# A change to a kernel

A Trainium2 kernel in raw Bass. Each change is traced through the code before it is run; then its result is given, and at the end why.

## The inputs

From the reference program:

~~~python
kernel_name = 'mk_pixart_seq_d2_seqx_r4_3214d6'
~~~

The reference program's inputs, by name, type and shape:

~~~text
x: float32 [32, 128, 256]
cond_1024: float32 [32, 256]
ctx_1024: float32 [32, 128, 256]
mask_BxS2_bf0: bool [32, 128]
L0_xcond_ada_w: float32 [256, 1536]
L0_xcond_ada_b: float32 [1536]
L0_xcond_qkv_w: float32 [256, 768]
L0_xcond_qkv_b: float32 [768]
L0_xcond_sa_proj_w: float32 [256, 256]
L0_xcond_sa_proj_b: float32 [256]
L0_xcond_q_w: float32 [256, 256]
L0_xcond_q_b: float32 [256]
L0_xcond_kv_w: float32 [256, 512]
L0_xcond_kv_b: float32 [512]
L0_xcond_ca_proj_w: float32 [256, 256]
L0_xcond_ca_proj_b: float32 [256]
L0_xcond_fc1_w: float32 [256, 1024]
L0_xcond_fc1_b: float32 [1024]
L0_xcond_fc2_w: float32 [1024, 256]
L0_xcond_fc2_b: float32 [256]
L1_xcond_ln1_w: float32 [512, 256]
L1_xcond_ln1_b: float32 [512]
L1_xcond_ln2_w: float32 [512, 256]
L1_xcond_ln2_b: float32 [512]
L1_xcond_ln3_w: float32 [512, 256]
L1_xcond_ln3_b: float32 [512]
L1_xcond_qkv_w: float32 [768, 256]
L1_xcond_sa_out_w: float32 [256, 256]
L1_xcond_q_w: float32 [256, 256]
L1_xcond_k_w: float32 [256, 256]
L1_xcond_v_w: float32 [256, 256]
L1_xcond_ca_out_w: float32 [256, 256]
L1_xcond_ffn_w1: float32 [1024, 256]
L1_xcond_ffn_b1: float32 [1024]
L1_xcond_ffn_w2: float32 [256, 1024]
L1_xcond_ffn_b2: float32 [256]
~~~

## The kernel

This version passes the check below. Parts that the changes do not touch are left out, as marked.

~~~python
# ... lines 1 to 3 stand in the diff
from concourse import mybir
F32 = mybir.dt.float32
F32R = mybir.dt.float32r
BF16 = mybir.dt.bfloat16
U8 = mybir.dt.uint8
U32 = mybir.dt.uint32
ALU = mybir.AluOpType
ACT = mybir.ActivationFunctionType
AX = mybir.AxisListType
P = 128
B, N, D, H = 32, 128, 256, 16
HD = D // H
DF = 4 * D
CT = D // P
FT = DF // P
GB = 4
NG = B // GB
GN = GB * N
# ... lines 22 to 25 left out
SELF, CROSS = 0, 1
ROWS = 4
SLOTS = 4
VW = HD + 1
V_ROW = H * VW + HD - 1
W_QKV = 0
W_SA = W_QKV + CT * 3 * D
W_Q = W_SA + CT * D
W_KV = W_Q + CT * D
W_CA = W_KV + CT * 2 * D
W_F1 = W_CA + CT * D
W_F2 = W_F1 + CT * DF
W_ALL = W_F2 + FT * D
CHUNK = W_ALL // 4
HALF = GN // 2
HIDDEN = 2 * FT
# ... lines 42 to 44 left out
GROUPS = LAYERS * NG
# ... lines 46 to 50 left out
KEYS_LAG = 3
FIRST_STATS, FIRST_Z, FIRST_LNT = -13, -12, -11
AT_CTX = -6
AT_MASK = 13
MOD_AT = (-14, 9, 21)
UNIT_AT = {-6: ("k", SELF, 0), -4: ("q", SELF, 0), -2: ("k", SELF, 1), 0: ("q", SELF, 1), 2: ("v", SELF, 0), 4: ("v", SELF, 1),
           8: ("k", CROSS, 0), 10: ("v", CROSS, 0), 12: ("k", CROSS, 1), 14: ("q", CROSS, 0), 16: ("v", CROSS, 1),
           18: ("q", CROSS, 1)}
UNITS = list(UNIT_AT.values())
ROPED = [unit for unit in UNITS if unit[0] != "v"]
KEYS_AT = {step + KEYS_LAG: unit for step, unit in UNIT_AT.items() if unit[0] == "k"}
def mlp_order(half):
    u = [("up", f) for f in range(HID_SLOTS)]
    for f in range(FT):
        u.append(("down", f))
        if f + HID_SLOTS < FT:
            u.append(("up", f + HID_SLOTS))
    return [(kind, FT * half + f) for kind, f in u]
# ... lines 69 to 71 left out
for _step, _n in zip(range(MLP_FROM, MLP_FROM + 8), (2, 6, 6, 6, 5, 4, 2, 1)):
    MLP_AT[_step], _rest = _rest[:_n], _rest[_n:]
    for _kind, _u in MLP_AT[_step]:
        if _kind == "up":
            GELU_AT.setdefault(max(_step, MLP_FROM + 1), []).append(_u)
            HIDDEN_AT.setdefault(max(_step, MLP_FROM + 1), []).append(("split", _u))
        elif _u % FT == FT - 1:
            OUT_AT[_step] = (0, 1) if _u < FT else (2, 3)
# ... lines 80 to 85 stand in the diff
            (NG, 6): (1, W_CA, 2 * CHUNK), (NG, 18): (2, 2 * CHUNK, 3 * CHUNK), (NG + 1, 3): (3, 3 * CHUNK, 4 * CHUNK)}
PIECES = list(SPLIT_AT)
def batch_at(step, lag):
    for s, start in enumerate(START):
        b, r = divmod(step - start - lag, 2)
        if r == 0 and 0 <= b < GB:
            yield s, b
def round_at(step, lag):
    for s, start in enumerate(START):
# ... lines 95 to 118 left out
    earlier = [((step + d * PERIOD, place, d), st, m) for d in groups for step, place, st, m in bank
               if (step + d * PERIOD, place, d) < here]
    if not earlier:
        return None
    (_, _, d), stage, m = max(earlier)
    return d, stage, m
def build_blocks(nc, a, x_mid, gates_dram, out):
    ctx = ExitStack()
    with ctx:
        def sb(name, shape, dt=F32):
            return ctx.enter_context(nc.sbuf_tensor(name, shape, dt))
        def bank(name):
            return ctx.enter_context(nc.psum_tensor(name, [P, 512], F32))
        def sem(name):
            return ctx.enter_context(nc.semaphore(name))
# ... lines 134 to 142 left out
        bias_rows = sb("bias_rows", [P, 4, D])
# ... lines 144 to 146 left out
        bias_mod = sb("bias_mod", [P, 20])
# ... lines 148 to 150 left out
        cond = sb("cond", [P, CT, B])
        silu = sb("silu", [P, CT, B])
# ... lines 153 to 159 left out
        x_new = sb("x_new", [P, GB, D])
# ... lines 161 to 175 left out
        q_t = [sb(f"q_t{s}", [P, CT, GN]) for s in range(2)]
# ... lines 177 to 191 left out
        bias_v_wide = hid[:].rearrange("p a n -> p (a n)").rearrange("p (s t n) -> p s t n", s=2, t=CT)
# ... lines 193 to 199 left out
        stage = [k_t[0][:].rearrange("p t e n -> p (t e n)"),
# ... lines 201 to 203 left out
        ada = [xs[:].rearrange("p a b c -> p (a b c)")[:, 0:6 * D],
               side[:].rearrange("p a b c -> p (a b c)")[:, 0:6 * D]]
# ... lines 206 to 212 stand in the diff
        p_turn = bank("p_turn")
# ... lines 214 to 219 stand in the diff
        half_made = sem("half_made")
        silu_step = sem("silu_step")
        mod_full = sem("mod_full")
        mod_step = sem("mod_step")
        gates_made = sem("gates_made")
        ln_loaded = sem("ln_loaded")
# ... lines 226 to 233 left out
        gate_ff_loaded = sem("gate_ff_loaded")
        mask_loaded = sem("mask_loaded")
# ... lines 236 to 241 stand in the diff
        keys_low = sem("keys_low")
        keys_high = sem("keys_high")
# ... lines 244 to 253 left out
        queries_less = sem("queries_less")
        scored_t = sem("scored_t")
        exps_made = sem("exps_made")
        mixed = sem("mixed")
# ... lines 258 to 267 left out
        x_updated = sem("x_updated")
        up_full = sem("up_full")
# ... lines 270 to 276 left out
        w_loaded = [sem(f"w_loaded{c}") for c in range(4)]
        w_new = [sem(f"w_new{c}") for c in range(4)]
        x_loaded = [sem(f"x_loaded{b}") for b in range(GB)]
        mod_copied = [sem(f"mod_copied{k}") for k in range(3)]
# ... lines 281 to 299 left out
        def attended(eng, group, j):
            eng.wait_ge(x_updated if layer_of(group) == 0 else y_moved, group * 8 + j + 1)
        def unit_moved(eng, group, n):
            kind, s, half = UNITS[n]
# ... lines 304 to 306 left out
            elif layer_of(group) == 1:
                eng.wait_ge(raw_made, (group - NG) * len(ROPED) + ROPED.index(UNITS[n]) + 1)
            elif kind == "q":
# ... lines 310 to 312 left out
        def z_slot(k, b):
            return 3 if k == 0 and b % 2 else k
# ... lines 315 to 320 stand in the diff
                (ada[1], a["L0_xcond_ada_w"][P:2 * P]),
                (bias_mod[:], a["bias_mod"]),
                (gate_bias, a["gate_bias"].partition_broadcast(B)),
# ... lines 324 to 328 left out
                (bias_rows[:], a["bias_rows"].partition_broadcast(P)),
# ... lines 330 to 332 left out
            ):
                sp.dma_start(dst, src).then_inc(c_loaded, 16)
            def load_weights(layer, c, to, signal):
                for name, col, kt, width in WEIGHTS[layer][c]:
                    at = col - c * CHUNK
                    dst = to[c][:, at:at + kt * width].rearrange("p (t n) -> p t n", t=kt)
                    sp.dma_start(dst, a[name].rearrange("(t p) n -> p t n", p=P)).then_inc(signal[c], 16)
            def load_x(group, b):
                src, row = (a["x"], group * GN) if layer_of(group) == 0 else (x_mid, (group - NG) * GN)
                if layer_of(group) == 1:
                    sp.wait_ge(stored, 16 * (GATE_STORES + group - NG + 1))
                sp.dma_start(x_new[:, b, :], src[row + b * N:row + (b + 1) * N, :]).then_inc(x_loaded[b], 16)
            def load_ctx(group):
                col = group % NG * GN
# ... lines 347 to 351 left out
            def store_x(group):
                dst, row = (x_mid if layer_of(group) == 0 else out), group % NG * GN
# ... lines 354 to 356 left out
            def body():
                for t in STEPS:
                    for group, step in live(t):
# ... lines 360 to 368 left out
                        if layer_of(group) == 0 and step == -7:
                            if group == 0:
                                sp.wait_ge(gates_made, 1)
                                sp.dma_start(gates_dram.rearrange("g b c -> b g c"),
                                             gate_rows.rearrange("b (g c) -> b g c", g=2)).then_inc(stored, 16)
                                sp.wait_ge(stored, 16)
                            else:
                                sp.wait_ge(gated_sa, group * 4)
                            load_gate(0, gate_sa.rearrange("p b c -> p (b c)"), group, gate_sa_loaded)
                        if layer_of(group) == 0 and step == AT_MASK - PERIOD + 1:
                            if group:
                                sp.wait_ge(mask_made, group)
                            sp.dma_start(mask_u8[:].bitcast(U32), a["mask"][group * (GN // 4):(group + 1) * (GN // 4)]
                                         .partition_broadcast(P)).then_inc(mask_loaded, 16)
                        if layer_of(group) == 0 and step == 24:
                            if group == NG - 1:
                                sp.wait_ge(ctx_lo_made, NG + 1)
                            elif group:
                                sp.wait_ge(gated_ff, group * 4)
                            load_gate(1, gate_ff(group).rearrange("p b c -> p (b c)"), group, gate_ff_loaded)
                        if (group, step) in CHUNK_AT:
                            sp.wait_ge(scored_t, group * 32 + (16 if step < PERIOD else 32))
# ... lines 391 to 405 stand in the diff
        @block.tensor
        def _(pe):
            def product(dst, lhs, rhs, first, last, shared=False):
                pe.matmul(dst, lhs[1], rhs[0], start=first, stop=False, skip_group_check=shared)
                pe.matmul(dst, lhs[0], rhs[1], start=False, stop=False, skip_group_check=shared)
                return pe.matmul(dst, lhs[0], rhs[0], start=False, stop=last, skip_group_check=shared)
            def w(col, kt, stride, lo, width):
                c = col + kt * stride + lo
                return w_hi[:, c:c + width], w_lo[:, c:c + width]
            def bank_free(group, bank, stage, n):
# ... lines 416 to 418 left out
                d, stage, m = before
                if stage == "mix":
                    pe.wait_ge(mix_moved, (group + d) * 8 + m + 1)
                elif stage == "norm":
                    pe.wait_ge(ln_moved[m // GB], (group + d) * 4 + m % GB + 1)
# ... lines 424 to 433 left out
            def turn_z(group, k, b):
                pe.wait_ge(z_made[k], group * 4 + b + 1)
                bank_free(group, MIX_BANK, "norm", 4 * k + b)
                for c in range(CT):
                    mm = pe.transpose(p_mix[:, c * P:(c + 1) * P], z[:, z_slot(k, b), c * P:(c + 1) * P], ident[:])
                mm.then_inc(z_turned[k], 1)
            def first_units(group, unit):
                kind, s, half = unit
# ... lines 442 to 453 left out
            def make_unit(group, n):
                kind, s, half = UNITS[n]
# ... lines 456 to 464 left out
                col, stride, at = {("k", SELF): (W_QKV, 3 * D, D), ("q", SELF): (W_QKV, 3 * D, 0),
                                   ("v", SELF): (W_QKV, 3 * D, 2 * D), ("k", CROSS): (W_KV, 2 * D, 0),
                                   ("v", CROSS): (W_KV, 2 * D, D), ("q", CROSS): (W_Q, D, 0)}[kind, s]
                for part in range(2):
                    for c in range(CT):
# ... lines 470 to 475 left out
                        mm = product(p_unit[:, part * HALF:(part + 1) * HALF], lhs, rhs, c == 0, c == CT - 1)
                mm.then_inc(unit_full, 1)
            def rows(r):
                return slice(32 * r, 32 * r + 32)
            def scores(group, s, b, h):
                if b % 2 == 0 and h == 0:
                    half = b // 2
                    pe.wait_ge(keys_low, group * 4 + 2 * s + half + 1)
                    pe.wait_ge(keys_high, group * 4 + 2 * s + half + 1)
                    pe.wait_ge(queries_made, group * 4 + 2 * s + half + 1)
# ... lines 486 to 492 stand in the diff
                if masked:
                    if b == 0 and h == 0:
                        pe.wait_ge(mask_made, group + 1)
                    for r in (2 * h, 2 * h + 1):
                        mask = mask_row[rows(r), tokens].unsqueeze(1).broadcast_to([32, SLOTS, N])
                        pe.matmul(score[r % 2][:].rearrange("p (x n) -> p x n", x=SLOTS), ones_row[rows(r), :], mask,
                                  start=True, stop=False, skip_group_check=True)
                def products(t):
                    for r in (2 * h, 2 * h + 1):
                        mm = pe.matmul(score[r % 2][:, t * 2 * N:(t + 1) * 2 * N].rearrange("p (e n) -> p e n", e=2),
                                       q_t[s][rows(r), t, tokens], k_t[s][rows(r), t, :, tokens],
                                       start=not masked, stop=True, skip_group_check=masked)
                        if t == CT - 1:
                            mm.then_inc(scored, 1)
                return products
# ... lines 508 to 514 stand in the diff
                    t, e = divmod(x, 2)
                    for r in (2 * h, 2 * h + 1):
                        mm = pe.matmul(score_t[r % 2][:, x * N:(x + 1) * N], k_t[s][rows(r), t, e, tokens],
                                       q_less[rows(r), j % 2, t, e, :], start=True, stop=True)
                        if x == SLOTS - 1:
                            mm.then_inc(scored_t, 1)
# ... lines 521 to 535 left out
            def turn_max(group, j):
                pe.wait_ge(max_made, group * 32 + 4 * j + 4)
                bank_free(group, TURN_BANK, "max", j)
                for x in range(SLOTS):
                    mm = pe.transpose(p_turn[:, x * P:(x + 1) * P], neg_max[:, j % 2, x * P:(x + 1) * P], ident[:])
                mm.then_inc(max_turned, 1)
            def mix_values(group, s, b):
# ... lines 543 to 546 left out
                for x in range(SLOTS):
                    for r in range(ROWS):
                        at = VW * (4 * x + r)
                        mm = pe.matmul(p_mix[rows(r), x * N:(x + 1) * N], v_pad[s][:, b, at:at + 32],
                                       probs_t[j % 2][:, r, x, :], start=True, stop=True, tile_position=(0, 32 * r))
                mm.then_inc(mixed, 1)
            def turn_heads(group, j):
                pe.wait_ge(mix_moved, group * 8 + j + 1)
                bank_free(group, TURN_BANK, "turn", j)
                for x in range(SLOTS):
                    mm = pe.transpose(p_turn[:, x * P:(x + 1) * P], mix_sb[:, x * P:(x + 1) * P], ident[:])
                mm.then_inc(turned_q, 1)
            def turn_back(group, j):
                pe.wait_ge(heads_made, group * 8 + j + 1)
                bank_free(group, TURN_BANK, "back", j)
                for c in range(CT):
                    mm = pe.transpose(p_turn[:, c * P:(c + 1) * P], heads[:, c * P:(c + 1) * P], ident[:])
                mm.then_inc(turned_back, 1)
            def project(group, s, b):
# ... lines 566 to 572 left out
                for t in range(CT):
                    mm = product(p_unit[:, 0:D], (heads_hi[:, t, :], heads_lo[:, t, :]),
                                 w(W_SA if s == SELF else W_CA, t, D, 0, D), t == 0, t == CT - 1)
                mm.then_inc(projected, 1)
            def up(group, u):
# ... lines 578 to 594 left out
                for c in range(CT):
                    mm = product(up_ring[u % 4][:, 0:HALF], w(W_F1, c, DF, f * P, P),
                                 (xm_hi[:, c, cols], xm_lo[:, c, cols]), c == 0, c == CT - 1)
                mm.then_inc(up_full, 1)
            def down(group, u):
# ... lines 600 to 606 left out
                pe.wait_ge(hid_hi_made, group * HIDDEN + u + 1)
                pe.wait_ge(hid_lo_made, group * HIDDEN + u + 1)
# ... lines 609 to 611 left out
                for k in range(2):
                    mm = product(p_out[:, k * D:(k + 1) * D],
                                 (hid_hi[:, slot, k * N:(k + 1) * N], hid_lo[:, slot, k * N:(k + 1) * N]),
                                 w(W_F2, f, D, 0, D), f == 0 and k == 0, f == FT - 1, shared=True)
# ... lines 616 to 621 stand in the diff
                            turn_max(group, 4 * s + b)
                    for group, step in live(t):
# ... lines 624 to 641 left out
                    for group, step in live(t):
                        for b in first_at(step, FIRST_LNT):
                            turn_z(group, 0, b)
                    for group, step in live(t):
                        for s, b in batch_at(step, AT_TURN_BACK):
                            turn_back(group, 4 * s + b)
# ... lines 648 to 687 stand in the diff
            def modulate(group, k, b):
                act.wait_ge(z_turned[k], group * 4 + b + 1)
                if b:
                    act.wait_ge(xt_lo_made[k], group * 4 + b)
                if b == 0:
                    act.wait_ge(mod_copied[k], group + 1)
                for c in range(CT):
                    op = act.activation(xt[:, k, c, :], p_mix[:, c * P:(c + 1) * P], ACT.Identity,
                                        scale=mod_now[k][:, c, b:b + 1], bias=mod_now[k][:, 2 + c, b:b + 1])
                op.then_inc(ln_moved[k], 1)
                act.wait_ge(ln_moved[k], group * 4 + b + 1)
                dst = xm_hi if k == 2 else xt_hi
                act.copy(dst[:, :, b * N:(b + 1) * N], xt[:, k, :, :]).then_inc(xt_hi_made[k], 1)
            def move_unit(group, n):
                unit = UNITS[n]
                kind, s, half = unit
                m = 2 * s + half
                cols = slice(half * HALF, (half + 1) * HALF)
                if kind == "k" and half == 0:
                    if group == 0:
                        act.wait_ge(w_lo_dve, 1 + s)
                    elif group == NG:
                        act.wait_ge(w_new_lo, 2 if s == SELF else 4)
                    elif group == NG + 1:
                        act.wait_ge(w_new_lo, 5 if s == SELF else 6)
                act.wait_ge(unit_full, group * len(UNITS) + n + 1)
                if kind == "v":
                    for b in range(2):
                        dst = v_pad[s][:, 2 * half + b, 0:H * VW].rearrange("p (h w) -> p h w", h=H)[:, :, 0:HD]
                        op = act.copy(dst, p_unit[:, b * D:(b + 1) * D].rearrange("p (h d) -> p h d", h=H))
                    op.then_inc(values_made, 1)
                elif layer_of(group) == 1:
                    if m or not (group == NG):
                        if kind == "q":
                            act.wait_ge(queries_made, group * 4 + m)
                        else:
                            act.wait_ge(keys_summed, (group - NG) * 4 + m)
                    elif kind == "k":
                        act.wait_ge(gated_sa, NG * 4)
                        act.wait_ge(gated_ff, NG * 4 - 4)
                    act.activation(raw[:, int(kind == "q"), :], p_unit[:], ACT.Copy,
                                   scale=SCALE if kind == "q" else 1.0).then_inc(raw_made, 1)
# ... lines 730 to 775 left out
            def split_ctx(group):
                act.wait_ge(ctx_loaded, group * 16 + 16)
                if not (group == 0):
                    act.wait_ge(unit_full, (group - 1) * len(UNITS) + UNITS.index(("v", CROSS, 1)) + 1)
                act.copy(ctx_hi[:], ctxt[:]).then_inc(ctx_hi_made, 1)
            def new_weights(at):
                c, lo, hi = SPLIT_AT[at]
                if lo == 0:
                    act.wait_ge(unit_full, (NG - 1) * len(UNITS) + UNITS.index(("v", SELF, 1)) + 1)
                elif lo == W_SA:
                    act.wait_ge(projected, NG * 8 - 4)
                elif lo == CHUNK:
                    act.wait_ge(unit_full, NG * len(UNITS))
                elif lo == W_CA:
                    act.wait_ge(projected, NG * 8)
                elif c == 2:
                    act.wait_ge(up_full, NG * HIDDEN)
                else:
                    act.wait_ge(hid_used, NG * HIDDEN)
                act.wait_ge(w_new[c], 16 * len(WEIGHTS[1][c]))
# ... lines 796 to 804 stand in the diff
                            exps(group, s, b, 2 * h + 1)
                    for group, step in live(t):
                        for s, b in batch_at(step, AT_MIX + ACT_MIX):
                            move_mix(group, 4 * s + b)
                    for group, step in live(t):
                        if step - ACT_UNIT in UNIT_AT:
                            move_unit(group, UNITS.index(UNIT_AT[step - ACT_UNIT]))
# ... lines 812 to 822 left out
                    for group, step in live(t):
                        for k, b in normed_at(step, AT_LNT + ACT_MOD, FIRST_LNT + ACT_MOD):
# ... lines 825 to 829 left out
            act.activation(silu_tmp[:], cond[:], ACT.Exp, scale=-1.0).then_inc(silu_step, 1)
            def split_weights(c):
# ... lines 832 to 838 stand in the diff
            def moments(group, k, b):
                if k == 0:
                    dve.wait_ge(x_loaded[b], group * 16 + 16)
                else:
                    attended(dve, group, 4 * (k - 1) + b)
                src = (x_new[:], x, x2)[k]
                dve.bn_stats(stats[:, k, b, :], src[:, b, :]).then_inc(stats_made[k], 1)
                dve.wait_ge(stats_made[k], group * 4 + b + 1)
                dve.sem_inc(dve_held, 1)
                dve.bn_aggr(mean_var[:, k, b, :], stats[:, k, b, :]).then_inc(moments_made[k], 1)
            def normalise(group, k, b):
                dve.wait_ge(rstd_made[k], group * 4 + b + 1)
                if b >= (2 if k == 0 else 1):
                    dve.wait_ge(z_turned[k], group * 4 + b - (1 if k == 0 else 0))
                src = (x_new[:], x, x2)[k]
                dve.tensor_scalar(z[:, z_slot(k, b), :], src[:, b, :], mean_var[:, k, b, 0:1], rstd[:, k, b:b + 1],
                                  ALU.subtract, ALU.mult).then_inc(z_made[k], 1)
            def high_keys_out(group, n):
                _, s, half = UNITS[n]
                dve.wait_ge(keys_low, group * 4 + 2 * s + half + 1)
                for t in range(CT):
                    op = dve.tensor_scalar(k_t[s][:, t, 1, half * HALF:(half + 1) * HALF],
                                           p_unit[:, t * HALF:(t + 1) * HALF], head_mask[:, 1:2],
                                           key_bias[:, 1, 2 * s + t:2 * s + t + 1], ALU.mult, ALU.add)
                op.then_inc(keys_high, 1)
            def swap(group, unit):
                kind, s, half = unit
# ... lines 866 to 869 left out
                dve.wait_ge(raw_made, (group - NG) * len(ROPED) + ROPED.index(unit) + 1)
# ... lines 871 to 887 left out
            def less_max(group, s, b):
# ... lines 889 to 893 left out
                dve.tensor_tensor(q_less[:, j % 2], p_turn[:].rearrange("p (t e n) -> p t e n", t=CT, e=2), own, ALU.add)\
                   .then_inc(queries_less, 1)
# ... lines 896 to 904 left out
            def low_heads(group, j):
                dve.wait_ge(heads_hi_made, group * 8 + j + 1)
                dve.tensor_tensor(heads_lo[:].rearrange("p t n -> p (t n)"), p_turn[:, 0:D],
                                  heads_hi[:].rearrange("p t n -> p (t n)").bitcast(F32), ALU.subtract)\
                   .then_inc(heads_lo_made, 1)
            def take_output(group, j):
                b = j % 4
                dve.wait_ge(projected, group * 8 + j + 1)
                if layer_of(group) == 1:
                    dst, src = (x, x_new[:]) if j < 4 else (x2, x)
                    if j == 4 and not (group == 0):
                        dve.wait_ge(stored, group * 16 + 16 * GATE_STORES)
                    dve.tensor_tensor(dst[:, b, :], p_unit[:, 0:D], src[:, b, :], ALU.add).then_inc(y_moved, 1)
                else:
                    if not (group == 0 and j < 2):
                        dve.wait_ge(x_updated, group * 8 + j - 1)
                    dve.tensor_tensor(delta[:, j % 2, :], p_unit[:, 0:D], bias_rows[:, j // 4, :], ALU.add)\
                       .then_inc(y_moved, 1)
            def split_hidden(group, u):
                dve.wait_ge(gelu_made, group * HIDDEN + u + 1)
                if u >= HID_SLOTS:
                    dve.wait_ge(hid_used, group * HIDDEN + u - HID_SLOTS + 1)
                dve.tensor_copy(hid_hi[:, u % HID_SLOTS, :], hid[:, u % 2, :]).then_inc(hid_hi_made, 1)
                dve.wait_ge(hid_hi_made, group * HIDDEN + u + 1)
                dve.tensor_tensor(hid_lo[:, u % HID_SLOTS, :], hid[:, u % 2, :],
                                  hid_hi[:, u % HID_SLOTS, :].bitcast(F32), ALU.subtract).then_inc(hid_lo_made, 1)
            def take_hidden_output(group, b):
                dve.wait_ge(hid_used, group * HIDDEN + FT * (b // 2 + 1))
                if b >= 2:
                    dve.wait_ge(x_done, group * 4 + b - 1)
                dve.tensor_tensor(delta_m[:, b % 2, :], p_out[:, b % 2 * D:(b % 2 + 1) * D], bias_rows[:, 2 + layer_of(group), :],
                                  ALU.add).then_inc(out_moved, 1)
            def copy_mod(group, k):
                if not (group == 0):
                    dve.wait_ge(ln_moved[k], group * 4)
                at = (0, 5, 9)[k]
                dve.tensor_copy(mod_now[k][:], mod[:, at:at + 4, bass.ds(group * GB, GB)]).then_inc(mod_copied[k], 1)
            def make_masks(group):
# ... lines 943 to 947 left out
                dve.tensor_copy(mask_now[:], mask_all[:, bass.ds(group * GB, GB)]).then_inc(mask_made, 1)
            def new_low_weights(at):
                c, lo, hi = SPLIT_AT[at]
                dve.wait_ge(w_new_hi, PIECES.index(at) + 1)
                dve.tensor_tensor(w_lo[:, lo:hi], new_stage[c][:, lo - c * CHUNK:hi - c * CHUNK],
# ... lines 953 to 960 stand in the diff
                    for group, step in live(t):
                        for k, b in normed_at(step, AT_Z, FIRST_Z):
# ... lines 963 to 988 left out
                    for group, step in live(t):
                        for what, n in HIDDEN_AT.get(step, ()):
                            if what == "split":
                                split_hidden(group, n)
                            else:
# ... lines 994 to 1000 stand in the diff
                        if layer_of(group) == 0 and step == AT_MASK:
                            make_masks(group)
            dve.memset(ones_row[:], 1.0).then_inc(ready, 1)
            dve.memset(neg_max[:], 0.0).then_inc(ready, 1)
            for s in range(2):
                dve.memset(v_pad[s][:], 0.0).then_inc(ready, 1)
            dve.memset(mod[:, 5:7, 0:B], 1.0).then_inc(ready, 1)
            dve.memset(mod[:, 7:9, 0:B], 0.0).then_inc(ready, 1)
            for layer in range(LAYERS):
                dve.memset(eps_cols[:, layer:layer + 1], EPS[layer]).then_inc(ready, 1)
            dve.wait_ge(ready, 4)
            for s in range(2):
                dve.memset(v_pad[s][:, :, 0:H * VW].rearrange("p b (h w) -> p b h w", h=H)[:, :, :, HD], 1.0)\
                   .then_inc(ready, 1)
            dve.wait_ge(silu_step, 1)
            dve.tensor_scalar(silu_tmp[:], silu_tmp[:], 1.0, None, ALU.add).then_inc(silu_step, 1)
# ... lines 1017 to 1019 left out
            dve.tensor_tensor(silu[:], cond[:], silu_tmp[:], ALU.mult).then_inc(silu_step, 1)
            dve.tensor_scalar(bias_cols[:, 4:8], bias_cols[:, 4:8], SCALE, None, ALU.mult).then_inc(ready, 1)
            for e in range(2):
                dve.tensor_scalar(key_bias[:, e], bias_cols[:, 0:4], head_mask[:, e:e + 1], one_row[:, e:e + 1],
# ... lines 1024 to 1056 stand in the diff
            def make_rstd(group, k, b):
                pool.wait_ge(moments_made[k], group * 4 + b + 1)
                pool.tensor_tensor(var_eps[:, k, b:b + 1], mean_var[:, k, b, 1:2], eps_cols[:, layer_of(group):layer_of(group) + 1], ALU.add)\
# ... lines 1060 to 1069 left out
            def add_output(group, j):
# ... lines 1071 to 1080 left out
                dst, src = (x, x_new[:]) if j < 4 else (x2, x)
# ... lines 1082 to 1091 left out
            def rotate(group, unit):
                kind, s, half = unit
# ... lines 1094 to 1096 left out
                if kind == "q":
                    pool.wait_ge(raw_made, g * len(ROPED) + n + 1)
                    src, turned = raw[:, 1, :], blocks(rot[:, 1, :])
                    near = q_t[s][:, :, half * HALF:(half + 1) * HALF].rearrange("p t (b n) -> p t b n", b=2)
                    dst, signal = near, queries_made
                else:
                    pool.wait_ge(swapped, g * len(ROPED) + n + 1)
                    src, turned = raw[:, 0, :], blocks(rot[:, 0, :])
                    near, dst, signal = blocks(src), turned, keys_summed
                pool.tensor_tensor(near, blocks(src), table(cos_t), ALU.mult).then_inc(cos_made, 1)
                if kind == "q":
# ... lines 1108 to 1111 left out
                pool.tensor_tensor(dst, near, turned, ALU.add).then_inc(signal, 1)
            def split_ctx(group):
                pool.wait_ge(ctx_hi_made, group + 1)
# ... lines 1115 to 1123 stand in the diff
                    for group, step in live(t):
                        for s, b in batch_at(step, AT_PROJ + DVE_OUT):
                            if layer_of(group) == 0:
                                add_output(group, 4 * s + b)
                    for group, step in live(t):
                        for k, b in normed_at(step, AT_LNT + ACT_MOD, FIRST_LNT + ACT_MOD):
# ... lines 1130 to 1139 left out
            def low_weights(c):
                pool.wait_ge(w_hi_made, c + 1)
                pool.tensor_tensor(w_lo[:, c * CHUNK:(c + 1) * CHUNK], stage[c],
                                   w_hi[:, c * CHUNK:(c + 1) * CHUNK].bitcast(F32), ALU.subtract).then_inc(w_lo_pool, 1)
# ... lines 1144 to 1147 left out
WEIGHTS = [
# ... lines 1149 to 1158 left out
    half = HD // 2
# ... lines 1160 to 1163 left out
def kernel(**inputs):
# ... lines 1165 to 1174 left out
    row = np.arange(P)
# ... lines 1176 to 1216 left out
    x_mid = nc.dram_tensor("x_mid", (B * N, D), F32, kind="Internal").ap()
# ... lines 1218 to 1222 left out
~~~

## The check

Each version is built for the chip and then run in the instruction-level simulator with its race detector on. The run must end, and the outputs must be finite and agree with the reference within bounds. A version can fail by a data race, a semaphore race, a deadlock, NaN or inf, wrong values, a read of memory that it has not written, or a refusal by the build. The simulator fills memory that was never written with NaN and refuses most reads of bytes that still belong to an earlier tile.

## Change 1, to the kernel above

~~~diff
--- before.py
+++ after.py
@@ -1,3 +1,4 @@
+import itertools
 from contextlib import ExitStack
 import numpy as np
 import concourse.bass as bass
@@ -80,6 +81,10 @@
             HIDDEN_AT.setdefault(_step, []).extend(("out", _b) for _b in OUT_AT[_step])
 assert not _rest
 LAST = max(MLP_AT) + 2
+MOD_FF_AT, MOD_LN_AT, BIAS_AT, GATE_ROWS_AT, MOD_ROWS_AT, BIAS_ROWS_AT = -11, -9, -8, -7, -6, -5
+FIRST_HI_AT = {-5: 1, -1: 2, 5: 3}
+FIRST_LO_POOL_AT = {-4: 1, 0: 2}
+FIRST_LO_DVE_AT = {-10: 0, 6: 3}
 STEPS = range(-PERIOD, (GROUPS - 1) * PERIOD + LAST + 1)
 CHUNK_AT = {(NG - 1, 11): 0, (NG - 1, 29): 1, (NG, 11): 2, (NG, 29): 3}
 SPLIT_AT = {(NG - 1, 14): (0, 0, W_SA), (NG - 1, 17): (0, W_SA, CHUNK), (NG, 3): (1, CHUNK, W_CA),
@@ -206,7 +211,7 @@
         gate_bias = delta[0:B].rearrange("p a c -> p (a c)")
         gate_rows = delta_m[0:B].rearrange("p a c -> p (a c)")
         lnw = [stage[3][:, m * CT * 2 * D:(m + 1) * CT * 2 * D].rearrange("p (t n) -> p t n", t=CT)
-               for m in range(2)] + [q_t[0][:]]
+               for m in range(2)] + [q_t[1][:]]
         score = [bank("score0"), bank("score1")]
         score_t = [bank("score_t0"), bank("score_t1")]
         p_mix = bank("p_mix")
@@ -214,6 +219,8 @@
         p_unit = bank("p_unit")
         p_out = bank("p_out")
         up_ring = score + score_t
+        p_mod, p_gate = score
+        p_mod_ln, p_bias = score_t
         c_loaded = sem("c_loaded")
         ready = sem("ready")
         dve_held = sem("dve_held")
@@ -236,6 +243,7 @@
         mask_made = sem("mask_made")
         bias_spread = sem("bias_spread")
         bias_turned = sem("bias_turned")
+        bias_added = sem("bias_added")
         ctx_hi_made = sem("ctx_hi_made")
         ctx_lo_made = sem("ctx_lo_made")
         unit_full = sem("unit_full")
@@ -315,6 +323,8 @@
         block = ctx.enter_context(nc.Block())
         @block.sync
         def _(sp):
+            for b in range(GB):
+                sp.dma_start(x_new[:, b, :], a["x"][b * N:(b + 1) * N, :]).then_inc(x_loaded[b], 16)
             for dst, src in (
                 (cond[:], a["condT"].rearrange("(t p) b -> p t b", p=P)),
                 (ada[0], a["L0_xcond_ada_w"][0:P]),
@@ -391,15 +401,13 @@
                             load_weights(1, CHUNK_AT[group, step], new_stage, w_new)
                         if step == LAST:
                             store_x(group)
-            for b in range(GB):
-                load_x(0, b)
             load_weights(0, 0, stage, w_loaded)
             for m in range(3):
                 sp.dma_start(lnw[m], a["ln_wT"][m].rearrange("(t p) n -> p t n", p=P)).then_inc(ln_loaded, 16)
             load_weights(0, 1, stage, w_loaded)
             load_weights(0, 2, stage, w_loaded)
             load_ctx(0)
-            sp.wait_ge(mod_full, 2)
+            sp.wait_ge(mod_full, 4)
             load_weights(0, 3, stage, w_loaded)
             body()
             sp.wait_ge(stored, 16 * (GATE_STORES + GROUPS))
@@ -486,7 +494,9 @@
                     if b == 0 and s == CROSS and group:
                         pe.wait_ge(gelu_made, group * HIDDEN)
                 j = 4 * s + b
-                if not (group == 0 and j == 0 and h == 0):
+                if group == 0 and j == 0 and h == 0:
+                    pe.wait_ge(gates_made, 1)
+                else:
                     pe.wait_ge(max_made, group * 32 + 4 * j + 2 * h)
                 masked = layer_of(group) == 0 and s == CROSS
                 tokens = slice(b * N, (b + 1) * N)
@@ -508,7 +518,9 @@
             def turned_scores(group, s, b, h):
                 j = 4 * s + b
                 pe.wait_ge(queries_less, group * 8 + j + 1)
-                if not (group == 0 and j == 0 and h == 0):
+                if group == 0 and j == 0 and h == 0:
+                    pe.wait_ge(bias_added, 1)
+                else:
                     pe.wait_ge(exps_made, group * 32 + 4 * j + 2 * h)
                 tokens = slice(b * N, (b + 1) * N)
                 def products(x):
@@ -616,6 +628,13 @@
                 mm.then_inc(hid_used, 1)
             def body():
                 for t in STEPS:
+                    if t == MOD_FF_AT:
+                        modulation((4, 3), 4)
+                        gate_products()
+                    elif t == MOD_LN_AT:
+                        modulation_ln()
+                    elif t == BIAS_AT:
+                        bias_products()
                     score_round(t)
                     for group, step in live(t):
                         for s, b in batch_at(step, AT_TURN_MAX):
@@ -648,40 +667,38 @@
                     for group, step in live(t):
                         for s, b in batch_at(step, AT_TURN_Q):
                             turn_heads(group, 4 * s + b)
+            def modulation(chunks, at):
+                for n, (chunk, o) in enumerate(itertools.product(chunks, range(CT))):
+                    for c in range(CT):
+                        mm = pe.matmul(p_mod[:, (at + n) * B:(at + n + 1) * B],
+                                       ada[c][:, chunk * D + o * P:chunk * D + (o + 1) * P], silu[:, c, :],
+                                       start=(c == 0), stop=(c == CT - 1))
+                mm.then_inc(mod_full, 1)
+            def gate_products():
+                for g, chunk in enumerate((2, 5)):
+                    for c in range(CT):
+                        mm = pe.matmul(p_gate[0:B, g * D:(g + 1) * D], silu[:, c, :],
+                                       ada[c][:, chunk * D:(chunk + 1) * D], start=(c == 0), stop=(c == CT - 1))
+                mm.then_inc(mod_full, 1)
+            def modulation_ln():
+                pe.wait_ge(ln_loaded, 16 * 3)
+                for n, (k, half, o) in enumerate(itertools.product(range(3), range(2), range(CT))):
+                    for c in range(CT):
+                        mm = pe.matmul(p_mod_ln[:, n * B:(n + 1) * B],
+                                       lnw[k][:, c, half * D + o * P:half * D + (o + 1) * P], cond[:, c, :],
+                                       start=(c == 0), stop=(c == CT - 1))
+                mm.then_inc(mod_full, 1)
+            def bias_products():
+                pe.wait_ge(bias_spread, 1)
+                for s, col in ((SELF, W_SA), (CROSS, W_CA - CHUNK)):
+                    pe.wait_ge(w_loaded[s], 16 * len(WEIGHTS[0][s]))
+                    for t in range(CT):
+                        mm = pe.matmul(p_bias[:, s * D:(s + 1) * D], bias_v_wide[:, s, t, :],
+                                       stage[s][:, col + t * D:col + (t + 1) * D], start=(t == 0), stop=(t == CT - 1))
+                mm.then_inc(bias_turned, 1)
             pe.wait_ge(c_loaded, 16 * CONST_LOADS)
             pe.wait_ge(silu_step, 4)
-            n = 0
-            for chunk in (1, 0, 4, 3):
-                for o in range(CT):
-                    for c in range(CT):
-                        mm = pe.matmul(p_mix[:, n * B:(n + 1) * B],
-                                       ada[c][:, chunk * D + o * P:chunk * D + (o + 1) * P], silu[:, c, :],
-                                       start=(c == 0), stop=(c == CT - 1))
-                    n += 1
-            for g, chunk in enumerate((2, 5)):
-                for c in range(CT):
-                    mm = pe.matmul(p_turn[0:B, g * D:(g + 1) * D], silu[:, c, :],
-                                   ada[c][:, chunk * D:(chunk + 1) * D], start=(c == 0), stop=(c == CT - 1))
-            mm.then_inc(mod_full, 1)
-            pe.wait_ge(ln_loaded, 16 * 3)
-            n = 0
-            for k in range(3):
-                for half in range(2):
-                    for o in range(CT):
-                        for c in range(CT):
-                            mm = pe.matmul(p_unit[:, n * B:(n + 1) * B],
-                                           lnw[k][:, c, half * D + o * P:half * D + (o + 1) * P], cond[:, c, :],
-                                           start=(c == 0), stop=(c == CT - 1))
-                        n += 1
-            mm.then_inc(mod_full, 1)
-            pe.wait_ge(bias_spread, 1)
-            for s, col in ((SELF, W_SA), (CROSS, W_CA - CHUNK)):
-                pe.wait_ge(w_loaded[s], 16 * len(WEIGHTS[0][s]))
-                for t in range(CT):
-                    mm = pe.matmul(p_out[:, s * D:(s + 1) * D], bias_v_wide[:, s, t, :],
-                                   stage[s][:, col + t * D:col + (t + 1) * D], start=(t == 0), stop=(t == CT - 1))
-            mm.then_inc(bias_turned, 1)
-            pe.wait_ge(mod_copied[0], 1)
+            modulation((1, 0), 0)
             body()
         @block.scalar
         def _(act):
@@ -796,9 +813,8 @@
                 act.copy(w_hi[:, lo:hi], new_stage[c][:, lo - c * CHUNK:hi - c * CHUNK]).then_inc(w_new_hi, 1)
             def body():
                 for t in STEPS:
-                    if t == 0:
-                        split_weights(2)
-                        split_weights(3)
+                    if t in FIRST_HI_AT:
+                        split_weights(FIRST_HI_AT[t])
                     for group, step in live(t):
                         for s, b, h in round_at(step, AT_EXP):
                             exps(group, s, b, 2 * h)
@@ -832,7 +848,6 @@
                 act.wait_ge(w_loaded[c], 16 * len(WEIGHTS[0][c]))
                 act.copy(w_hi[:, c * CHUNK:(c + 1) * CHUNK], stage[c]).then_inc(w_hi_made, 1)
             split_weights(0)
-            split_weights(1)
             body()
         @block.vector
         def _(dve):
@@ -953,8 +968,23 @@
                                   w_hi[:, lo:hi].bitcast(F32), ALU.subtract).then_inc(w_new_lo, 1)
             def body():
                 for t in STEPS:
-                    if t == 0:
-                        low_weights(3)
+                    if t in FIRST_LO_DVE_AT:
+                        low_weights(FIRST_LO_DVE_AT[t])
+                    if t == FIRST_LNT:
+                        modulation(0, 0, 1, p_mod[:, 0:4 * B], bias_mod[:, 0:4], 0)
+                        copy_mod(0, 0)
+                    elif t == GATE_ROWS_AT:
+                        dve.wait_ge(mod_full, 3)
+                        dve.tensor_tensor(gate_rows, p_gate[0:B, :], gate_bias, ALU.add).then_inc(gates_made, 1)
+                    elif t == MOD_ROWS_AT:
+                        modulation(0, 2, 2, p_mod[:, 4 * B:8 * B], bias_mod[:, 4:8], 1)
+                        for k in range(3):
+                            modulation(1, k, 4, p_mod_ln[:, k * 4 * B:(k + 1) * 4 * B], bias_mod[:, 8 + 4 * k:12 + 4 * k], 2 + k)
+                    elif t == BIAS_ROWS_AT:
+                        dve.wait_ge(bias_turned, 1)
+                        dve.tensor_tensor(bias_rows[:, 0:2, :].rearrange("p s n -> p (s n)"),
+                                          bias_rows[:, 0:2, :].rearrange("p s n -> p (s n)"), p_bias[:], ALU.add)\
+                           .then_inc(bias_added, 1)
                     for group, step in live(t):
                         if layer_of(group) == 0 and UNIT_AT.get(step - DVE_KEYS, "v")[0] == "k":
                             high_keys_out(group, UNITS.index(UNIT_AT[step - DVE_KEYS]))
@@ -994,7 +1024,7 @@
                                 take_hidden_output(group, n)
                     for group, step in live(t):
                         for k in range(3):
-                            if step == MOD_AT[k]:
+                            if step == MOD_AT[k] and (group or k):
                                 copy_mod(group, k)
                         if (group, step) in SPLIT_AT:
                             new_low_weights((group, step))
@@ -1024,33 +1054,21 @@
                                   ALU.mult, ALU.add).then_inc(ready, 1)
             dve.tensor_scalar(mask_all[:], mask_cols_u8[:], MASKED, None, ALU.mult).then_inc(ready, 1)
             dve.tensor_copy(bias_v_wide, bias_v[:].unsqueeze(3).broadcast_to([P, 2, CT, P])).then_inc(bias_spread, 1)
-            dve.wait_ge(mod_full, 1)
-            def put_mod(layer, k, src, bias):
+            dve.wait_ge(ready, 14)
+            def modulation(layer, k, full, src, bias, n):
                 row = 0 if k == 0 else 1 + 4 * k
+                dve.wait_ge(mod_full, full)
                 dve.tensor_tensor(mod[:, row:row + 4, layer * B:(layer + 1) * B],
                                   src.rearrange("p (m b) -> p m b", m=4),
                                   bias.unsqueeze(2).broadcast_to([P, 4, B]), ALU.add).then_inc(mod_step, 1)
-            for m, k in enumerate((0, 2)):
-                put_mod(0, k, p_mix[:, m * 4 * B:(m + 1) * 4 * B], bias_mod[:, 4 * m:4 * m + 4])
-            dve.tensor_tensor(gate_rows, p_turn[0:B, :], gate_bias, ALU.add).then_inc(gates_made, 1)
-            dve.wait_ge(mod_full, 2)
-            for k in range(3):
-                put_mod(1, k, p_unit[:, k * 4 * B:(k + 1) * 4 * B], bias_mod[:, 8 + 4 * k:12 + 4 * k])
-            dve.wait_ge(mod_step, 5)
-            for layer, k in ((0, 0), (0, 2), (1, 0), (1, 1), (1, 2)):
-                row = 0 if k == 0 else 1 + 4 * k
+                dve.wait_ge(mod_step, 2 * n + 1)
                 scales = mod[:, row:row + 2, layer * B:(layer + 1) * B]
                 dve.tensor_scalar(scales, scales, 1.0, None, ALU.add).then_inc(mod_step, 1)
-            dve.wait_ge(mod_step, 10)
-            dve.wait_ge(ready, 14)
+                dve.wait_ge(mod_step, 2 * n + 2)
             def low_weights(c):
                 dve.wait_ge(w_hi_made, c + 1)
                 dve.tensor_tensor(w_lo[:, c * CHUNK:(c + 1) * CHUNK], stage[c],
                                   w_hi[:, c * CHUNK:(c + 1) * CHUNK].bitcast(F32), ALU.subtract).then_inc(w_lo_dve, 1)
-            dve.wait_ge(bias_turned, 1)
-            dve.tensor_tensor(bias_rows[:, 0:2, :].rearrange("p s n -> p (s n)"),
-                              bias_rows[:, 0:2, :].rearrange("p s n -> p (s n)"), p_out[:], ALU.add)
-            low_weights(0)
             body()
         @block.gpsimd
         def _(pool):
@@ -1115,9 +1133,8 @@
                 pool.tensor_tensor(ctx_lo[:], ctxt[:], ctx_hi[:].bitcast(F32), ALU.subtract).then_inc(ctx_lo_made, 1)
             def body():
                 for t in STEPS:
-                    if t == 0:
-                        low_weights(1)
-                        low_weights(2)
+                    if t in FIRST_LO_POOL_AT:
+                        low_weights(FIRST_LO_POOL_AT[t])
                     for group, step in live(t):
                         for k, b in normed_at(step, AT_STATS, FIRST_STATS):
                             make_rstd(group, k, b)
~~~

### Trace

1. Hunks in order.
 - Import of `itertools`; new step constants `MOD_FF_AT = -11`, `MOD_LN_AT = -9`, `BIAS_AT = -8`, `GATE_ROWS_AT = -7`, `MOD_ROWS_AT = -6`, `BIAS_ROWS_AT = -5`, and three `FIRST_*` tables of weight splits.
 - `lnw[2]` moves from `q_t[0]` to `q_t[1]`.
 - `p_mod, p_gate = score`; `p_mod_ln, p_bias = score_t`. The setup products leave `p_mix`, `p_turn`, `p_unit`, `p_out`. New semaphore `bias_added`.
 - SP: `x_new` loads go first; the wait becomes `mod_full >= 4`.
 - PE: the first scores wait on `gates_made`, the first turned scores on `bias_added`. Setup products become functions called inside the step loop; `pe.wait_ge(mod_copied[0], 1)` is removed.
 - ACT, DVE, Pool: weight splits spread over steps; DVE additions spread over t = -11, -7, -6, -5; `copy_mod(0, 0)` moves to t = -11.

2. `mod_full`. PE increments: `modulation((1, 0), 0)` gives 1; at t = -11 `modulation((4, 3), 4)` gives 2 and `gate_products` gives 3; at t = -9 `modulation_ln` gives 4. DVE waits 1 at t = -11, 3 at -7, then 2 and 4 at -6. SP waits 4 before overwriting `stage[3]`, where `lnw[0]` and `lnw[1]` lie, so those reads are finished. One engine increments in order, so the values are unambiguous.

3. Could SP's wait for 4 hang? PE reaches t = -9 after `turn_z` for earlier batches. Those need `z_made` from DVE at t = -12 and -11, hence `x_new`, which SP now issues first. ACT's `modulate` needs `mod_copied[0]` from DVE t = -11, which needs only `mod_full` 1. `ln_loaded`, `w_loaded[0..2]` and context loads are issued before the wait. No cycle in the printed lines.

4. `mod_step` and `ready`. `modulation` with n = 0..4 leaves 2n + 2, so the waits are 1, 2, 3, 4, up to 9, 10. `ready` sums to 1 + 1 + 2 + 2 + 2 (layers) + 2 + 1 + 2 + 1 = 14, all before the moved wait. Rows: k = 0 gives 0:4, k = 2 gives 9:13, matching `at = (0, 5, 9)`. `bias_mod[:, 0:4]` pairs with chunks (1, 0) over two o values, 4 columns of 32, and 4:8 with (4, 3). `copy_mod(0, 0)` runs once because of `(group or k)`.

5. Weights. CHUNK is 8192 / 4 = 2048. ACT raises `w_hi_made` to 1 before the body, 2 at -5, 3 at -1, 4 at 5. DVE low chunk 0 at -10 waits 1; Pool chunk 1 at -4 waits 2, chunk 2 at 0 waits 3; DVE chunk 3 at 6 waits 4. Per-engine order of the low signals is unchanged. Is `stage[0]`, which is `k_t[0]`, overwritten before `bias_products` reads it at t = -8? The first key unit is made at step -6 and `move_unit` waits `w_lo_dve >= 1` and `unit_full >= 1`; PE matmuls complete in program order, so that increment follows the bias products. Closed. Locations of `stage[1..3]` are not printed; the wait `w_lo_dve, 1 + s` before writing `k_t[1]` still demands chunk 3's low part.

6. `lnw[2]` in `q_t[1]`: CT * 2 * D = 1024 elements, equal to `[CT, GN]`. PE reads it at t = -9; the cross query unit is made at step 14, and its mover waits `unit_full`. `ada` lies in `xs` and `side`, now read as late as t = -11. The SP gate load waits `gates_made`, which follows `mod_full` 3. Whether another early buffer shares `side` is in lines left out.

7. Score banks at first attention use. `scores` at j = 0, h = 0 waits `gates_made`, from t = -7, yet DVE reads `p_mod` again at -6. Is score0 overwritten too early? The same function also waits `keys_high`, raised by DVE at a step no earlier than -6 and after the modulations, which block on `mod_step` 4 up to 10. Closed. For score_t, `bias_added` at -5 comes after those blocking waits, so it covers `p_mod_ln` and is itself the `p_bias` read.

8. `bias_rows`, written at -5, is read by `take_output` on DVE after `projected`; the turned scores that lead to that value waited on `bias_added`. Ordered through PE.

9. Bank score0 at t = -11. PE writes `p_mod[:, 0:4 * B]`, increments `mod_full` to 1 and enters the loop. DVE executes `modulation(0, 0, 1, p_mod[:, 0:4 * B], ...)`: it waits for 1, then reads columns 0 to 127 on 128 partitions. PE's next writes are `modulation((4, 3), 4)`, into columns 128 to 255 of the same bank on the same partitions. What makes PE wait for that read? Before it, `body` shows only steps below -11: group 0 has its first `turn_z` at `FIRST_LNT = -11`, its first unit at -6, and at t = -11 the modulation stands ahead of `score_round(t)` and `turn_z`. The new functions have no wait on `mod_step` or `mod_copied`.

10. The removed block contained `pe.wait_ge(mod_copied[0], 1)`, which followed the DVE reads of the old setup banks. Formerly, all four chunks went into `p_mix` before `mod_full` 1, so no PE write of that bank could meet the read. Now the bank is handed to DVE while half of it is still to be written. The column sets are disjoint, but that does not help: the Trainium skill on PSUM states that TensorE writing while VectorE reads one bank and 32-partition quadrant is a collision, disjoint columns included, with no arbitration by the hardware, and asks for guarding by bank.

11. Timing only makes it more likely. DVE's work up to -12 needs `x_new`, issued first by SP, and before it, like PE, the constant loads, through `silu_step`; none of these waits is on PE, so DVE can reach its wait on `mod_full` while PE is still at these products. PE then issues eight more matmuls into score0 and the gate products into score1, without a pause.

12. Other banks at setup: `p_gate` is score1 alone, read after 3; `p_mod_ln` and `p_bias` have a bank each and are read after their own full counts; the second `p_mod` read at -6 follows all PE writes of score0 before scores. No further conflict there.

13. Weighing: no hang, count error or wrong column appears in the printed lines. The one open fault is PE's write against DVE's read in score0 at t = -11, unordered by any printed wait. The remaining doubt is an unseen wait in omitted PE lines for steps below -11, or a detector that compares bytes rather than banks. The forecast is a data race, as a PSUM bank conflict.

Verdict before the run: it fails with a data race (chance of passing: 30 in 100).

### Result

The version failed with a data race.

~~~text
PsumBankConflict: PSUM bank conflict (core 0): DVE READ(score0) and the earlier PE WRITE(score0) both use PSUM bank 0, partitions 0-31, and nothing orders them: the earlier instruction is PE instruction #16 and engine DVE is only synchronized with PE instructions through #8.
Prior Instruction I-392 :  PE Matmult out=[dt.float32@score0_set+224:[[512, 128], [1, 32]]] in=[dt.float32@silu_set+32:[[64, 128], [1, 32]], dt.float32@side_set+896:[[2048, 128], [1, 128]]] start_tensor_calc=False stop_tensor_calc=True tile_size=(128, 128) tile_position=(0, 0)  update:S[mod_full]++1
Current Instruction I-22396 : DVE TensorTensor wait:S[mod_full]>=1 out=[dt.float32@mod_set:[[832, 128], [64, 4], [1, 32]]] in=[dt.float32@score0_set:[[512, 128], [1, 128]], dt.float32@bias_mod_set:[[20, 128], [1, 4], [0, 32]]] op=AluOpType.add  update:S[mod_step]++1
~~~

## Trying a fix

Step 9 found it: `PE instruction #16` ends `modulation((4, 3), 4)`, while `mod_full` 1 covers PE only through #8, before DVE reads `score0`. PE needs the completion of that read, `mod_step` 1; waiting there keeps the first modulation early, and no other printed bank is split this way.

~~~diff
--- before.py
+++ after.py
@@ -630,4 +630,5 @@
                 for t in STEPS:
                     if t == MOD_FF_AT:
+                        pe.wait_ge(mod_step, 1)
                         modulation((4, 3), 4)
                         gate_products()
~~~

The increment of `mod_step` to 1 sits on DVE's read, so PE's second writes follow it; the increment to 2 waits for 1 on DVE and cannot disturb the count. DVE needs only `mod_full` 1 for that read, already raised, so no printed cycle arises. The risk is a hidden fault in shared storage such as `side` or a `stage` buffer, whose other users are left out. A pass is the likelier outcome. Chance of passing: 77 in 100.

The patched version passed the check.

The run confirms that PE's wait for `mod_step` 1 orders the pair; the patched version was not run on a chip. The patch is a cure. It gives up the overlap of DVE's first read with `modulation((4, 3), 4)` and, behind it in PE's order, `gate_products()`. Another place to mend is DVE's first wait: `mod_full` 2 instead of 1 would hold the read until score0 is fully written.

## Why change 1 failed

The deciding rule is on the Trainium skill's PSUM page: accesses by two engines must be ordered per bank and 32-partition quadrant, disjoint columns included. The kernel before the change wrote all four chunks to `p_mix` before its one signal, and PE later waited for `mod_copied[0]`. A chip would be harmed when the two accesses overlap: the page measures `PSUM_COLLISION` and wrong read data for such a pair; this kernel on a chip is not run.

The trace in hindsight. The trace reached the real cause. Step 9 decided it, and step 10 supplied the bank rule and the lost wait. Step 7's "no earlier than -6" rests on `DVE_KEYS`, whose value is left out, and step 9's view of the steps before -11 rests partly on PE lines left out. The message settles both doubts of step 13: no unseen wait orders the pair, and the detector does compare banks, since columns 0–127 and 224–255 share no byte. Step 6's question about `side` stays open in the printed lines; the patched version leaves those buffers as they were and passed the check.

To carry over. When matmuls that filled one PSUM bank before a single signal are split into parts with separate signals, check for each bank that the consumer released by the first part cannot read while the second part is still writing in a 32-partition quadrant that both touch, whatever the columns.
